# A change to a kernel

A Trainium2 kernel in raw Bass. Each change is traced through the code before it is run; then its result is given, and at the end why.

## The inputs

From the reference program:

~~~python
kernel_name = 'mk_lm_tower_d2_tok_ids256_r4_8cbc64'
~~~

The reference program's inputs, by name, type and shape:

~~~text
x: int32 [1, 2048]
L0_tok_leaf_ids: int32 [2048, 8]
L0_tok_op_ids: int32 [2048, 7]
L0_tok_comp_emb: float32 [256, 64]
L0_tok_op_emb: float32 [64, 64]
L0_tok_W_bin: float32 [192, 64]
L0_tok_b_bin: float32 [64]
L0_tok_gamma: float32 [64]
L0_tok_beta: float32 [64]
L0_attn_Wq: float32 [4, 64, 64]
L0_attn_Wk: float32 [4, 64, 64]
L0_attn_Wv: float32 [4, 64, 64]
L0_attn_Wo: float32 [4, 64, 64]
L0_attn_bo: float32 [4, 64]
L0_attn_g1: float32 [4, 64]
L0_attn_b1: float32 [4, 64]
L0_attn_W1: float32 [4, 64, 256]
L0_attn_bf1: float32 [4, 256]
L0_attn_W2: float32 [4, 256, 64]
L0_attn_bf2: float32 [4, 64]
L0_attn_g2: float32 [4, 64]
L0_attn_b2: float32 [4, 64]
L0_ffn_ln_w: float32 [64]
L0_ffn_ln_b: float32 [64]
L0_ffn_W: float32 [64, 64]
L0_ffn_b: float32 [64]
L1_attn_w_qkv: float32 [64, 192]
L1_attn_w_proj: float32 [64, 64]
L1_attn_b_proj: float32 [64]
L1_attn_slopes: float32 [8]
L1_ffn_gamma: float32 [64]
L1_ffn_beta: float32 [64]
L1_ffn_Wr: float32 [64, 8]
L1_ffn_br: float32 [8]
L1_ffn_W1: float32 [8, 64, 128]
L1_ffn_b1: float32 [8, 128]
L1_ffn_W2: float32 [8, 128, 64]
L1_ffn_b2: float32 [8, 64]
~~~

## The kernel

This version passes the check below. Parts that the changes do not touch are left out, as marked.

~~~python
from contextlib import ExitStack
import concourse.bass as bass
from concourse import mybir
import numpy as np
P = 128
D = 64
S = 2048
HALVES = 2
COLS = S // HALVES
CH = 512
NCH = COLS // CH
NB = COLS // P
NG = 4
GC = COLS // NG
NT = S // P
HEADS = 8
DH = D // HEADS
LAYERS = 4
FF = 256
ITERS = 30
E = 8
HID = 128
LEAVES = 8
SLOTS = 16
EPS = 1e-5
NORM_GAIN = 100.0
HOT_BUFS = 4
# ... lines 28 to 31 left out
ALU = mybir.AluOpType
ACT = mybir.ActivationFunctionType
AX = mybir.AxisListType
WEIGHTS = [
# ... lines 36 to 43 left out
CONSTS = [
# ... lines 45 to 48 left out
LAYER_A = [("wqv", 2 * P), ("wk", P), ("wo", D), ("g1", 1), ("b1", 1), ("bo", 1)]
LAYER_B = [("w1", HALVES * FF), ("w2", 2 * D), ("bf1", 2), ("bf2", 1), ("g2", 1), ("b2", 1)]
def offsets(table):
    out, at = {}, 0
    for name, width in table:
        out[name] = (at, width)
        at += width
    return out, at
W_AT, W_N = offsets(WEIGHTS)
C_AT, C_N = offsets(CONSTS)
A_AT, A_N = offsets(LAYER_A)
B_AT, B_N = offsets(LAYER_B)
LATE = W_AT["dec_q"][0]
def build(nc, token_idx, id_table, weights, consts, layer_a, layer_b, out):
    ctx = ExitStack()
    with ctx:
        def sb(name, shape, dt=F32):
            return ctx.enter_context(nc.sbuf_tensor(name, shape, dt))
        def sem(name):
            return ctx.enter_context(nc.semaphore(name))
# ... lines 69 to 72 left out
        def W(name):
            at, n = W_AT[name]
            return wt[:, at:at + n]
        def C(name):
            at, n = C_AT[name]
            return ct[:, at:at + n]
        def A(name):
            at, n = A_AT[name]
            return la[:, at:at + n]
        def B(name):
            at, n = B_AT[name]
            return lb[:, at:at + n]
        def big(name):
            return sb(name, [P, COLS])
        def chunk(t, c):
            return t[:, c * CH:(c + 1) * CH]
        def group(t, g):
            return t[:, g * GC:(g + 1) * GC]
        ps = ctx.enter_context(nc.psum_tensor("ps", [P, 8, CH], F32))
# ... lines 92 to 118 left out
        def view(k, inner=None):
            t = space[:, k, :]
            return t if inner is None else t.rearrange("p (n w) -> p n w", w=inner)
# ... lines 122 to 130 left out
        squares = big("squares")
# ... lines 132 to 135 left out
        v_tok = view(2, D)
        q_max = sb("q_max", [P, NT, HEADS])
        q_sh = view(3, D)
        q_e = view(4, D)
        q_sum = sb("q_sum", [P, NT, HEADS])
        q_inv = sb("q_inv", [P, NT, HEADS])
        q_n = view(5, D)
        q_T = view(6)
# ... lines 144 to 150 left out
        mix = sb("mix", [P, P])
        act_h = sb("act_h", [P, 4, CH])
        f_state = view(0)
        f_tanh = view(1)
        f_mid = view(2)
        f_gate = view(4)
        f_wt = sb("f_wt", [P, P])
        f_w = sb("f_w", [P, P])
        f_sumsq = sb("f_sumsq", [P, NG, 4])
        f_rstd_sb = sb("f_rstd_sb", [P, NG, 4])
        minus_half = sb("minus_half", [P, 4])
        f_squares = sb("f_squares", [P, NT, D + 1])
        f_tok = view(5)
        f_c = sb("f_c", [P, 1])
        f_c_gain = sb("f_c_gain", [P, 1])
        dq = view(0)
        dk = view(1)
        dqd = view(2)
        q_heads = sb("q_heads", [P, 2, HALVES, HEADS, 2 * P])
        kd_tok = view(3, D)
        dv_tok = view(4, D)
        pick_b = sb("pick_b", [P, E * P], BF16)
        slope_neg = sb("slope_neg", [P, 1])
        row_neg = sb("row_neg", [P, D])
        heads_neg = sb("heads_neg", [P, HEADS])
        q_decay = sb("q_decay", [P, P])
        k_decay = sb("k_decay", [P, D])
        block_decay = sb("block_decay", [P, 1])
        decay = sb("decay", [P, HEADS, P])
        updates = view(5, D)
        state = view(6, D)
        state_rows = sb("state_rows", [P, NT, D])
        scored = act_h
        d_out = view(7)
        xn = view(0)
        logits = sb("logits", [P, NT, E])
        top = sb("top", [P, NT, 8])
        top_i = sb("top_i", [P, NT, 8], U32)
        top_f = sb("top_f", [P, NT, 2])
        gap = sb("gap", [P, NT])
        gap_e = sb("gap_e", [P, NT])
        den = sb("den", [P, NT])
        w_1 = sb("w_1", [P, NT])
        w_2 = sb("w_2", [P, NT])
        pick_1 = sb("pick_1", [P, NT, E])
        pick_2 = sb("pick_2", [P, NT, E])
        share_1 = sb("share_1", [P, NT, E])
        share_2 = sb("share_2", [P, NT, E])
        share = sb("share", [P, NT, E])
        share_rest = sb("share_rest", [P, NB, HALVES * E])
        share_parts = sb("share_parts", [P, NB, 3, HALVES * E], BF16)
        share_T = view(1).bitcast(BF16)[:, 0:COLS]
        share_w = view(2, CH)
        y_part = view(3, CH)
        out_tok = view(4, P)
        weights_in = sem("weights_in")
        late_weights_in = sem("late_weights_in")
        row_stats = sem("row_stats")
        rows_summed = sem("rows_summed")
        hn_ready = sem("hn_ready")
        consts_in = sem("consts_in")
        idx_in = sem("idx_in")
        ids_in = sem("ids_in")
        layer_a_in = sem("layer_a_in")
        layer_b_in = sem("layer_b_in")
        pool_zeroed = sem("pool_zeroed")
        slopes_ready = sem("slopes_ready")
        decay_masked = sem("decay_masked")
        v_heads_ready = sem("v_heads_ready")
        d_stated = sem("d_stated")
        vec_order = sem("vec_order")
        act_order = sem("act_order")
        pe_prep = sem("pe_prep")
        vec_prep = sem("vec_prep")
        act_prep = sem("act_prep")
        ids_wide_ps = sem("ids_wide_ps")
        ids_wide_sb = sem("ids_wide_sb")
        onehot_ready = sem("onehot_ready")
        tree_sq = sem("tree_sq")
        tree_var = sem("tree_var")
        tree_rstd = sem("tree_rstd")
        tree_node = sem("tree_node")
        ln_in = sem("ln_in")
        ln_centered = sem("ln_centered")
        ln_squared = sem("ln_squared")
        ln_var = sem("ln_var")
        ln_rstd = sem("ln_rstd")
        qv_ready = sem("qv_ready")
        k_ready = sem("k_ready")
# ... lines 240 to 261 left out
        f_state_ready = sem("f_state_ready")
        f_tanh_ready = sem("f_tanh_ready")
        f_mid_ready = sem("f_mid_ready")
        f_gate_ready = sem("f_gate_ready")
        f_squared = sem("f_squared")
        f_rstd = sem("f_rstd")
        f_centred = sem("f_centred")
        f_mapped = sem("f_mapped")
        f_summed = sem("f_summed")
# ... lines 271 to 273 left out
        d_qk_ps = sem("d_qk_ps")
        d_kv_ps = sem("d_kv_ps")
        d_q_ready = sem("d_q_ready")
        d_k_ready = sem("d_k_ready")
        d_kv_ready = sem("d_kv_ready")
        d_heads_ready = sem("d_heads_ready")
        d_upd_ps = sem("d_upd_ps")
        d_state_ready = sem("d_state_ready")
        d_scores = sem("d_scores")
# ... lines 283 to 285 left out
        d_proj = sem("d_proj")
# ... lines 287 to 302 left out
            def __init__(self, eng, s):
                self.eng, self.s, self.n, self.loop = eng, s, 0, None
            def did(self, ins):
                ins.then_inc(self.s, 1)
                self.n += 1
            def wait(self):
                n = self.n
                if self.loop is not None:
                    i, base, per = self.loop
                    n = i * per + n
                self.eng.wait_ge(self.s, n)
            def enter(self, i, per):
                self.loop = (i, self.n, per)
            def leave(self, count):
                _, base, per = self.loop
                assert self.n - base == per, self.n - base
                self.n = base + per * count
                self.loop = None
        UNITS = [(1, k, c) for k in range(4) for c in range(NCH)] \
            + [(2, k, c) for k in range(2) for c in range(NCH)] + [(3, 0, c) for c in range(NCH)]
        OP_SLOT = {1: LEAVES, 2: LEAVES + 4, 3: LEAVES + 6}
        KEEP_SLOT = SLOTS - 1
        LEAF_STEPS = [(n, half) for n, u in enumerate(UNITS) if u[0] == 1 for half in range(HALVES)]
        UPPER = [(n, half) for n, u in enumerate(UNITS) if u[0] > 1 for half in range(HALVES)]
        STEPS = len(LEAF_STEPS) + len(UPPER) // 3
        UPPER_FROM = len(LEAF_STEPS) // HALVES
        def sources(step):
            if step < len(LEAF_STEPS):
                n, half = LEAF_STEPS[step]
                _, k, c = UNITS[n]
                return [(slot, half, c) for slot in (2 * k, 2 * k + 1, OP_SLOT[1] + k)]
            q = 3 * (step - len(LEAF_STEPS))
            return [(OP_SLOT[UNITS[n][0]] + UNITS[n][1], half, UNITS[n][2]) for n, half in UPPER[q:q + 3]]
        def steps_for(n):
            return HALVES * (n + 1) if n < UPPER_FROM else len(LEAF_STEPS) + (HALVES * (n - UPPER_FROM) + 1) // 3 + 1
        def hot_row(n, half, row):
            if n < UPPER_FROM:
                return onehot[:, (HALVES * n + half) % HOT_BUFS, row, :]
            return upper_hot[:, HALVES * (n - UPPER_FROM) + half, :]
        def bank(n):
            return ps[:, n, :]
        SUM_BANKS = 3
        def sum_bank(n):
            return bank((3, 4, 7)[n % SUM_BANKS])
        def centred(g):
            return ps[:, g, 0:GC]
        def mapped(g):
            return ps[:, (g + NG - 1) % NG, GC:2 * GC]
        def runs(s, back, ending, t):
            return back > t if ending else not (isinstance(s, int) and s < back)
        block = ctx.enter_context(nc.Block())
# ... lines 354 to 373 left out
        def _(pool):
# ... lines 375 to 378 left out
            nc.gpsimd.memset(mix[:, :], 0.0).then_inc(pool_zeroed, 1)
            nc.gpsimd.memset(state_rows[:, :, :], 0.0).then_inc(pool_zeroed, 1)
            for h in range(HEADS):
                pool.wait_ge(act_prep, h + 3)
# ... lines 383 to 385 left out
            nc.gpsimd.memset(minus_half[:, :], -0.5).then_inc(pool_order, 1)
            nc.gpsimd.memset(f_squares[:, :, D:D + 1], EPS * D).then_inc(pool_order, 1)
            pool.wait_ge(pool_order, 2)
            with pool.Fori(0, ITERS) as i:
                for g in range(NG):
                    pool.wait_ge(f_summed, i * NG + (g + 1))
                    nc.gpsimd.tensor_tensor(f_rstd_sb[:, g, :], f_sumsq[:, g, :], minus_half[:, :], ALU.pow).then_inc(f_rstd, 1)
        @block.tensor
        def _(pe):
            def mm(o, l, r, start=True, stop=True, **kw):
                return nc.tensor.matmul(o, l, r, start=start, stop=stop, **kw)
            pe.wait_ge(weights_in, 16)
# ... lines 398 to 418 left out
            def spread(g):
                if g >= 1:
                    pe.wait_ge(ids_wide_sb, g)
                for b, (slot, half, c) in enumerate(sources(g)):
                    last = mm(bank(b), ident_b[:, half * SLOTS + slot:half * SLOTS + slot + 1].broadcast_to([P, P]), chunk(ids_T, c))
                last.then_inc(ids_wide_ps, 1)
            def passes(n):
                level = UNITS[n][0]
                out = []
                if level == 1:
                    out = [(part[:, v, side * D:(side + 1) * D], 2 * side + v)
                           for part in (leaf_hi, leaf_mid, leaf_lo) for side in range(2) for v in range(2)]
                return out + [(op_hm[:, :], 4), (op_lo[:, :], 4)]
            def gather(n, some, ending):
                for q, (part, row) in enumerate(some):
                    for half in range(HALVES):
                        last = mm(sum_bank(n)[half * D:(half + 1) * D, :], part, hot_row(n, half, row),
                                  UNITS[n][0] == 1 and not ending and q == 0, ending and q == len(some) - 1,
                                  skip_group_check=True)
                        if ending and q == len(some) - 1:
                            last.then_inc(rows_summed, 1)
            def variance(n):
                pe.wait_ge(tree_sq, n + 1)
                mm(bank(5 + n % 2), C("mean"), squares[:, (n % 2) * CH:(n % 2 + 1) * CH]).then_inc(tree_var, 1)
            for g in range(HALVES):
                spread(g)
# ... lines 445 to 469 left out
            def centre(n, c):
                pe.wait_ge(ln_in, n * NCH + (c + 1))
                mm(bank(c), C("center"), chunk(x, c)).then_inc(ln_centered, 1)
            def mean_square(n, c):
                pe.wait_ge(ln_squared, n * NCH + (c + 1))
                mm(bank(2 + c), C("mean"), chunk(squares, c)).then_inc(ln_var, 1)
            def ln(n):
                for c in range(NCH):
                    centre(n, c)
                for c in range(NCH):
                    mean_square(n, c)
            ln(0)
            ln(1)
            with pe.Fori(0, LAYERS) as i:
# ... lines 484 to 500 left out
                def turn_queries(c):
                    pe.wait_ge(q_normed, i * NCH + (c + 1))
                    for j in range(4 * c, 4 * c + 4):
                        last = nc.tensor.transpose(ps[:, 4 + c, (j % 4) * P:(j % 4 + 1) * P],
                                                   q_n[:, 2 * j:2 * j + 2, :].rearrange("p h d -> p (h d)"), C("ident"))
                    last.then_inc(q_turned, 1)
# ... lines 507 to 521 left out
                mm(ps[0:D, 2, 0:D], ctx_T[:, :], A("wo"))
                mm(ps[D:P, 2, 0:D], ctx_T[:, :], A("wo")).then_inc(mix_ps, 1)
                turn_queries(1)
                pe.wait_ge(mix_ready, i + 1)
# ... lines 526 to 531 left out
                def up(u):
                    c, half, m = ups[u]
                    if u % 4 == 0:
                        pe.wait_ge(hn_ready, i * 2 * NCH + (NCH + c + 1))
                    if u >= 4:
                        pe.wait_ge(gelu_ready, i * len(ups) + (u - 3))
                    mm(bank(4 + u % 4), B("w1")[:, (half * 2 + m) * P:(half * 2 + m + 1) * P], chunk(hn, c)).then_inc(up_ready, 1)
                def down_pair(u):
                    pe.wait_ge(gelu_ready, i * len(ups) + (u + 2))
                    for v in (u, u + 1):
                        c, half, m = ups[v]
                        last = mm(ps[half * D:(half + 1) * D, c, :], B("w2")[:, m * D:(m + 1) * D], act_h[:, v % 4, :],
                                  m == 0, m == 1)
                        last.then_inc(down_ready, 1)
# ... lines 546 to 558 left out
            for g in range(NG):
                pe.wait_ge(f_state_ready, g // 2 + 1)
                mm(bank(4 + g)[:, 0:GC], C("ident"), group(f_state, g)).then_inc(f_turned, 1)
            def slot(s, t, ending=False):
                if runs(s, 1, ending, t):
                    g = (t - 1) % NG
                    pe.wait_ge(f_gate_ready, s)
                    for k in range(2):
                        j = 2 * g + k
                        last = mm(centred(g)[:, k * P:(k + 1) * P], f_gate[:, j * P:(j + 1) * P], C("center"))
                    last.then_inc(f_centred, 1)
                    if runs(s, 2, ending, t):
                        pe.wait_ge(f_squared, s - 1)
                    for k in range(2):
                        j = 2 * g + k
                        last = mm(mapped(g)[:, k * P:(k + 1) * P], f_gate[:, j * P:(j + 1) * P], f_w[:, :])
                    last.then_inc(f_mapped, 1)
                if runs(s, 3, ending, t):
                    g = (t - 3) % NG
                    pe.wait_ge(f_scaled, s - 2)
                    for k in range(2):
                        j = 2 * g + k
                        last = nc.tensor.transpose(bank(4 + g)[:, k * P:(k + 1) * P], f_tok[:, j * P:(j + 1) * P], C("ident"))
                    last.then_inc(f_turned, 1)
            for t in range(NG):
                slot(t, t)
            with pe.Fori(1, ITERS) as i:
                for t in range(NG):
                    slot(i * NG + t, t)
            for t in range(3):
                slot(ITERS * NG + t, t, True)
            ln(N9 + 1)
            pe.wait_ge(late_weights_in, 16)
            for c in range(NCH):
                pe.wait_ge(hn_ready, 2 * LAYERS * NCH + (c + 1))
                mm(bank(c), W("dec_q"), chunk(hn, c)).then_inc(d_qk_ps, 1)
                for j in range(4 * c, 4 * c + 4):
                    last = mm(ps[:, 4 + j // 2, (j % 2) * 2 * P:(j % 2 + 1) * 2 * P], hn[:, j * P:(j + 1) * P], W("dec_kv"))
                    if j % 2 == 1:
                        last.then_inc(d_kv_ps, 1)
            for c in range(NCH):
                mm(bank(2 + c), W("dec_k"), chunk(hn, c)).then_inc(d_qk_ps, 1)
            pe.wait_ge(d_kv_ready, 4)
            for n in range(NT):
                mm(ps[0:D, 4 + n // 8, (n % 8) * D:(n % 8 + 1) * D], kd_tok[:, n, :], dv_tok[:, n, :])
                last = mm(ps[D:P, 4 + n // 8, (n % 8) * D:(n % 8 + 1) * D], kd_tok[:, n, :], dv_tok[:, n, :])
            last.then_inc(d_upd_ps, 1)
            score_units = [(j, g, half) for j in range(NB) for g in range(2) for half in range(HALVES)]
            def score(u):
                j, g, half = score_units[u]
                quarter = j // 2
                if u % 8 < 4:
                    pe.wait_ge(d_heads_ready, quarter * HALVES * HEADS + (u % 8 + 1) * 4)
                if u >= 4:
                    pe.wait_ge(d_scored, u - 3)
                rhs = q_heads[:, quarter % 2, half, 4 * g:4 * g + 4, (j % 2) * P:(j % 2 + 1) * P]
                mm(bank(u % 4), dk[:, j * P:(j + 1) * P], rhs).then_inc(d_scores, 1)
            def spend_pair(u):
                j, g, _ = score_units[u]
                o = [ps[half * D:(half + 1) * D, 6 + j // 4, (j % 4) * P:(j % 4 + 1) * P] for half in range(HALVES)]
                pe.wait_ge(d_scored, u + 2)
                for h in range(4):
                    for half in range(HALVES):
                        last = mm(o[half], v_heads[:, 2 * j + half, (4 * g + h) * D:(4 * g + h + 1) * D],
                                  scored[:, (u + half) % 4, h * P:(h + 1) * P], g == 0 and h == 0, False)
                        if h == 3:
                            last.then_inc(d_block_out, 1)
                if g == 1:
                    if j == 0:
                        pe.wait_ge(d_state_ready, 2)
                    for half in range(HALVES):
                        mm(o[half], state_rows[:, 2 * j + half, :], dqd[:, j * P:(j + 1) * P], False, True).then_inc(d_stated, 1)
            pe.wait_ge(d_k_ready, NCH)
            score(0)
            score(1)
            for u in range(0, len(score_units), 2):
                if u + 2 < len(score_units):
                    score(u + 2)
                    score(u + 3)
                if u == 0:
                    pe.wait_ge(v_heads_ready, 2)
                spend_pair(u)
            for c in range(NCH):
                pe.wait_ge(d_out_sb, c + 1)
                mm(bank(c), W("dec_proj"), chunk(d_out, c)).then_inc(d_proj, 1)
            ln(N9 + 2)
            ln(N9 + 3)
            pe.wait_ge(hn_ready, (2 * LAYERS + 2) * NCH)
            for j in range(NB):
                last = mm(bank(4)[:, j * 2 * E:(j + 1) * 2 * E], xn[:, j * P:(j + 1) * P], W("moe_wr"))
            last.then_inc(logits_ps, 1)
            units = [(e, c, half) for e in range(E) for c in range(NCH) for half in range(HALVES)]
            def up(u):
                e, c, half = units[u]
                if u >= 4:
                    pe.wait_ge(m_gelu, u - 3)
                mm(bank(u % 4), W("moe_w1")[:, (half * E + e) * P:(half * E + e + 1) * P], chunk(xn, c)).then_inc(m_up, 1)
            up(0)
            up(1)
            up(2)
            pe.wait_ge(share_ready, 1)
            for j in range(NB):
                last = nc.tensor.transpose(ps[:, 5, :].bitcast(BF16)[0:3 * 2 * E, j * P:(j + 1) * P],
                                           share_parts[:, j, :, :].rearrange("p k e -> p (k e)"), ident_b[:, :])
            last.then_inc(share_turned, 1)
            pe.wait_ge(share_T_ready, 2)
            for u in range(len(units)):
# ... lines 666 to 675 left out
                pe.wait_ge(m_gelu, u + 1)
                last = mm(ps[half * D:(half + 1) * D, 4 + v % 2, :], W("moe_w2")[:, e * D:(e + 1) * D], act_h[:, u % 4, :])
                if half == 1:
                    last.then_inc(m_down, 1)
            for c in range(NCH):
                pe.wait_ge(m_added, (E - 1) * NCH + c + 1)
                for j in range(4 * c, 4 * c + 4):
                    last = nc.tensor.transpose(ps[:, c, (j % 4) * P:(j % 4 + 1) * P], hres[:, j * P:(j + 1) * P], C("ident"))
                last.then_inc(final_turned, 1)
        @block.scalar
        def _(act):
            order = Order(act, act_order)
            A_ = nc.scalar.activation
# ... lines 689 to 694 left out
            order.wait()
            A_(tab_rstd[:, :], tab_rstd[:, :], ACT.Exp, scale=-0.5).then_inc(act_prep, 1)
            act.wait_ge(pe_prep, 4)
            act.wait_ge(vec_prep, 3)
            A_(ids_T[0:HALVES * SLOTS, :], ps[:, 3, :].bitcast(BF16)[0:HALVES * SLOTS, :], ACT.Copy).then_inc(act_prep, 1)
            def widen(g):
                act.wait_ge(ids_wide_ps, g + 1)
                if g >= 2:
                    act.wait_ge(onehot_ready, g - 1)
                A_(ids_wide[:, g % 2, :, :], ps[:, 0:3, :], ACT.Copy).then_inc(ids_wide_sb, 1)
            def root_mean(n):
                act.wait_ge(rows_summed, HALVES * (n + 1))
                if n >= 2:
                    act.wait_ge(tree_var, n - 1)
                sq = squares[:, (n % 2) * CH:(n % 2 + 1) * CH]
                A_(sq, sum_bank(n), ACT.Square, bias=tree_bias[:, 0:1]).then_inc(tree_sq, 1)
            def root_rest(n):
                lg = logs[:, (n % 2) * CH:(n % 2 + 1) * CH]
                act.wait_ge(tree_var, n + 1)
                order.did(A_(lg, bank(5 + n % 2), ACT.Ln, bias=eps_col[:, 0:1]))
                if n >= 2:
                    act.wait_ge(tree_node, n - 1)
                order.wait()
                A_(rstd[:, (n % 2) * CH:(n % 2 + 1) * CH], lg, ACT.Exp, scale=-0.5).then_inc(tree_rstd, 1)
            decays = [(decay[:, h, :], C("diff"), heads_neg[:, h:h + 1]) for h in range(HEADS)] \
                + [(q_decay[:, :], C("pos_row"), slope_neg[:, 0:1]), (k_decay[:, :], row_neg[:, :], C("pos_left")),
# ... lines 721 to 723 left out
            for n in range(len(UNITS)):
# ... lines 725 to 733 left out
                for dst, src, scale in decays[2 * (n - 5):2 * (n - 4)] if n >= 5 else []:
                    A_(dst, src, ACT.Exp, scale=scale).then_inc(act_prep, 1)
            root_rest(len(UNITS) - 1)
            def ln_square(n, c):
                act.wait_ge(ln_centered, n * NCH + (c + 1))
                A_(chunk(squares, c), bank(c), ACT.Square).then_inc(ln_squared, 1)
            def ln_root(n, c):
                act.wait_ge(ln_var, n * NCH + (c + 1))
                order.did(A_(chunk(logs, c), bank(2 + c), ACT.Ln, bias=eps_col[:, 0:1]))
                order.wait()
                A_(chunk(rstd, c), chunk(logs, c), ACT.Exp, scale=-0.5).then_inc(ln_rstd, 1)
            def ln(n):
                for c in range(NCH):
                    ln_square(n, c)
                for c in range(NCH):
                    ln_root(n, c)
            ln(0)
            ln(1)
            with act.Fori(0, LAYERS) as i:
# ... lines 753 to 757 left out
                for c in range(NCH):
                    for b in range(2 * c, 2 * c + 2):
                        act.wait_ge(q_shifted, i * 4 + (b + 1))
                        A_(v_tok[:, 4 * b:4 * b + 4, :], bank(4 + b).rearrange("p (n w) -> p n w", n=4)[:, :, D:2 * D],
                           ACT.Copy).then_inc(v_tok_ready, 1)
                    A_(q_e[:, 8 * c:8 * c + 8, :], q_sh[:, 8 * c:8 * c + 8, :], ACT.Exp).then_inc(q_exped, 1)
                for c in range(NCH):
                    act.wait_ge(k_turned, i * NCH + (c + 1))
                    A_(k_tok[:, 4 * c:4 * c + 4, :], bank(2 + c).rearrange("p (j w) -> p j w", j=4),
                       ACT.Copy).then_inc(k_tok_ready, 1)
                for c in range(NCH):
                    act.wait_ge(q_turned, i * NCH + (c + 1))
                    A_(chunk(q_T, c), bank(4 + c), ACT.Copy).then_inc(q_T_ready, 1)
                ln(i * 2 + 2)
                act.wait_ge(layer_b_in, i * 16 + 16)
                for u in range(8):
# ... lines 774 to 776 left out
                    m = u // 2 % 2
                    A_(act_h[:, u % 4, :], bank(4 + u % 4), ACT.Gelu, bias=B("bf1")[:, m:m + 1]).then_inc(gelu_ready, 1)
                nc.scalar.preload_act_table_set(log_exp)
                for c in range(NCH):
# ... lines 781 to 783 left out
            nc.scalar.preload_act_table(ACT.Silu)
            def slot(s, t, ending=False):
                if runs(s, 1, ending, t):
                    g = (t - 1) % NG
                    act.wait_ge(f_mid_ready, s)
                    A_(group(f_gate, g), group(f_mid, g), ACT.Silu, scale=1.0 / NORM_GAIN).then_inc(f_gate_ready, 1)
                if not ending:
                    act.wait_ge(f_turned, s + 1)
                    A_(group(f_tanh, t), bank(4 + t)[:, 0:GC], ACT.Tanh, bias=f_c[:, 0:1], scale=1.0 / NORM_GAIN).then_inc(f_tanh_ready, 1)
                if runs(s, 1, ending, t):
                    g = (t - 1) % NG
                    act.wait_ge(f_centred, s)
                    A_(f_squares[:, 4 * g:4 * g + 4, 0:D].rearrange("p (j h) d -> p j h d", h=HALVES),
                       centred(g).rearrange("p (j h d) -> p j h d", j=2, h=HALVES),
                       ACT.Square).then_inc(f_squared, 1)
            for t in range(NG):
                slot(t, t)
            with act.Fori(1, ITERS) as i:
                for t in range(NG):
                    slot(i * NG + t, t)
            for t in range(3):
                slot(ITERS * NG + t, t, True)
            nc.scalar.preload_act_table_set(log_exp)
            ln(2 + 2 * LAYERS)
            for c in range(NCH):
                act.wait_ge(d_qk_ps, c + 1)
                A_(chunk(dq, c), bank(c), ACT.Copy, scale=DH ** -0.5).then_inc(d_q_ready, 1)
            for c in range(NCH):
                act.wait_ge(d_qk_ps, NCH + c + 1)
                A_(chunk(dk, c), bank(2 + c), ACT.Copy).then_inc(d_k_ready, 1)
            act.wait_ge(d_q_ready, NCH)
            for quarter in range(NB // 2):
                if quarter >= 2:
                    act.wait_ge(d_scores, (quarter - 1) * 8)
                for g, half in ((0, 0), (0, 1), (1, 0), (1, 1)):
                    for h in range(4 * g, 4 * g + 4):
                        m = half * HEADS + h
                        A_(q_heads[:, quarter % 2, half, h, :], dq[:, quarter * 2 * P:(quarter + 1) * 2 * P], ACT.Copy,
                           scale=C("head_mask")[:, m:m + 1]).then_inc(d_heads_ready, 1)
            for c in range(NCH):
                act.wait_ge(d_stated, (c + 1) * NB)
                A_(chunk(d_out, c), bank(6 + c), ACT.Copy).then_inc(d_out_sb, 1)
            ln(3 + 2 * LAYERS)
            ln(4 + 2 * LAYERS)
            act.wait_ge(gap_ready, 1)
            A_(gap_e[:, :], gap[:, :], ACT.Exp).then_inc(gap_exped, 1)
            for u in range(E * NCH * HALVES):
                e, v = u // (NCH * HALVES), u // HALVES
                act.wait_ge(m_up, u + 1)
                if u >= 4 and u % 2 == 0:
                    act.wait_ge(m_down, v - 1)
                A_(act_h[:, u % 4, :], bank(u % 4), ACT.Gelu, bias=W("moe_b1")[:, e:e + 1]).then_inc(m_gelu, 1)
                if u % 2 == 1:
                    act.wait_ge(share_w_ps, v + 1)
                    if v >= 2:
                        act.wait_ge(m_added, v - 1)
                    A_(share_w[:, v % 2, :], bank(6 + v % 2), ACT.Copy).then_inc(share_w_ready, 1)
            for c in range(NCH):
                act.wait_ge(final_turned, c + 1)
                A_(out_tok[:, 4 * c:4 * c + 4, :], bank(c).rearrange("p (j w) -> p j w", j=4), ACT.Copy).then_inc(final_tok, 1)
        @block.vector
        def _(dve):
            order = Order(dve, vec_order)
            V = nc.vector
            def TT(o, a, b, op):
                return V.tensor_tensor(o, a, b, op)
            def TS(o, a, s1, s2, op0, op1):
                return V.tensor_scalar(o, a, s1, s2, op0, op1)
            def STT(o, a, s, b, op0, op1):
                return V.scalar_tensor_tensor(out=o, in0=a, scalar=s, in1=b, op0=op0, op1=op1)
            order.did(V.memset(eps_col[:, :], EPS))
# ... lines 855 to 867 left out
            order.wait()
            last = TT(comp_n[:, 0, :], comp_n[:, 0, :], W("tok_beta_row"), ALU.add)
            order.did(last)
            TT(comp_n[:, 1, :], comp_n[:, 1, :], W("tok_beta_row"), ALU.add).then_inc(vec_prep, 1)
            order.wait()
            dve.wait_ge(consts_in, 16)
# ... lines 874 to 923 left out
            def normal(n):
                level, k, c = UNITS[n]
                dve.wait_ge(tree_rstd, n + 1)
                o = chunk(norm_tmp, n % 2)
                r = chunk(rstd, n % 2)
                order.did(STT(o, sum_bank(n), tree_bias[:, 0:1], r, ALU.add, ALU.mult))
                order.wait()
                dst = node1[k] if level == 1 else node2[k] if level == 2 else hres
                TS(chunk(dst, c), o, W("tok_gamma"), W("tok_beta"), ALU.mult, ALU.add).then_inc(tree_node, 1)
            for g in range(HALVES):
                compare(g)
# ... lines 935 to 959 left out
            order.wait()
            TS(f_c_gain[:, :], f_c[:, :], NORM_GAIN, None, ALU.mult, ALU.bypass).then_inc(vec_prep, 1)
            def ln(n, c, dst, inc, gamma=None, beta=None, plus=None, post=None):
                dve.wait_ge(ln_rstd, n * NCH + (c + 1))
                if gamma is None and plus is None:
                    TT(chunk(dst, c), bank(c), chunk(rstd, c), ALU.mult).then_inc(inc, 1)
                    return
                order.did(TT(chunk(norm_tmp, c), bank(c), chunk(rstd, c), ALU.mult))
                order.wait()
                if plus is not None:
                    TT(chunk(dst, c), chunk(norm_tmp, c), chunk(plus, c), ALU.add).then_inc(inc, 1)
                else:
                    TS(chunk(dst, c), chunk(norm_tmp, c), gamma, beta, ALU.mult, ALU.add).then_inc(inc, 1)
            for c in range(NCH):
                ln(0, c, x, ln_in, plus=C("pe"))
            def residual(c, src):
                order.did(TT(chunk(hres, c), chunk(hres, c), src, ALU.add))
                order.wait()
                V.tensor_copy(chunk(x, c), chunk(hres, c)).then_inc(ln_in, 1)
            def layer(i, last=False):
                dve.wait_ge(layer_a_in, i * 16 + 16)
                for c in range(NCH):
# ... lines 982 to 999 left out
                for c in range(NCH):
# ... lines 1001 to 1005 left out
                    order.wait()
                    TT(q_n[:, t, :].rearrange("p n (h d) -> p n h d", h=HEADS),
                       q_e[:, t, :].rearrange("p n (h d) -> p n h d", h=HEADS),
                       q_inv[:, t, :].unsqueeze(3).broadcast_to([P, 8, HEADS, DH]), ALU.mult).then_inc(q_normed, 1)
                dve.wait_ge(k_exped, i * NCH + NCH)
                TT(k_half[:, :], k_sums[:, 0:1], k_sums[:, 1:2], ALU.add).then_inc(k_summed, 1)
                dve.wait_ge(ctx_ready, i * 2 + 2)
                dve.wait_ge(pool_zeroed, 2)
                TT(ctx_T[:, :], ps[:, 0, 0:D], C("head_block"), ALU.mult).then_inc(ctx_masked, 1)
                dve.wait_ge(k_total, i + 1)
                order.did(V.reciprocal(k_inv[:, :], bank(1)[:, 0:1]))
                order.wait()
                dve.wait_ge(mix_ps, i + 1)
                order.did(TS(mix[0:D, 0:D], ps[0:D, 2, 0:D], k_inv[0:D, 0:1], DH ** -0.5, ALU.mult, ALU.mult))
                order.wait()
                TS(mix[D:P, D:P], ps[D:P, 2, 0:D], k_inv[D:P, 0:1], DH ** -0.5, ALU.mult, ALU.mult).then_inc(mix_ready, 1)
                for c in range(NCH):
                    dve.wait_ge(attn_ready, i * NCH + (c + 1))
                    STT(chunk(x, c), bank(6 + c), A("bo"), chunk(x, c), ALU.add, ALU.add).then_inc(ln_in, 1)
                dve.wait_ge(layer_b_in, i * 16 + 16)
                for c in range(NCH):
                    ln(i * 2 + 2, c, hn, hn_ready, gamma=B("g2"), beta=B("b2"))
                for c in range(NCH):
                    dve.wait_ge(down_ready, i * 8 + (4 * c + 4))
                    dve.wait_ge(ln_in, (i * 2 + 3) * NCH)
                    layer_out = STT(chunk(x, c), bank(c), B("bf2"), chunk(x, c), ALU.add, ALU.add)
                    if last:
                        order.did(layer_out)
                        order.wait()
                        residual(c, chunk(x, c))
                    else:
                        layer_out.then_inc(ln_in, 1)
            with dve.Fori(0, LAYERS - 1) as i:
                order.enter(i, 16)
                layer(i)
            order.leave(LAYERS - 1)
            layer(LAYERS - 1, True)
            N9 = 1 + 2 * LAYERS
            dve.wait_ge(pool_order, 2)
            for c in range(NCH):
                dve.wait_ge(ln_rstd, N9 * NCH + (c + 1))
                order.did(TT(chunk(norm_tmp, c), bank(c), chunk(rstd, c), ALU.mult))
                order.wait()
                TS(chunk(f_state, c), chunk(norm_tmp, c), NORM_GAIN, f_c_gain[:, 0:1], ALU.mult, ALU.subtract).then_inc(f_state_ready, 1)
            def slot(s, t, ending=False):
                if runs(s, 2, ending, t):
                    g = (t - 2) % NG
                    dve.wait_ge(f_rstd, s - 1)
                    dve.wait_ge(f_mapped, s - 1)
                    TT(group(f_tok, g).rearrange("p (j h d) -> p j h d", j=2, h=HALVES),
                       mapped(g).rearrange("p (j h d) -> p j h d", j=2, h=HALVES),
                       f_rstd_sb[:, g, :].rearrange("p (j h) -> p j h", j=2).unsqueeze(3).broadcast_to([P, 2, HALVES, D]), ALU.mult).then_inc(f_scaled, 1)
                if not ending:
                    dve.wait_ge(f_tanh_ready, s + 1)
                    STT(group(f_mid, t), bank(4 + t)[:, 0:GC], f_c_gain[:, 0:1], group(f_tanh, t), ALU.add, ALU.add).then_inc(f_mid_ready, 1)
                if runs(s, 1, ending, t):
                    g = (t - 1) % NG
                    dve.wait_ge(f_squared, s)
                    V.tensor_reduce(f_sumsq[:, g, :], f_squares[:, 4 * g:4 * g + 4, :], AX.X, ALU.add).then_inc(f_summed, 1)
            for t in range(NG):
                slot(t, t)
            with dve.Fori(1, ITERS) as i:
                for t in range(NG):
                    slot(i * NG + t, t)
            for t in range(3):
                slot(ITERS * NG + t, t, True)
            for c in range(NCH):
                dve.wait_ge(f_turned, ITERS * NG + 2 * c + 2)
                for g in (2 * c, 2 * c + 1):
                    order.did(TS(group(norm_tmp, g), bank(4 + g)[:, 0:GC], 1.0 / NORM_GAIN, f_c[:, 0:1], ALU.mult, ALU.add))
                order.wait()
                residual(c, chunk(norm_tmp, c))
            for c in range(NCH):
                ln(N9 + 1, c, hn, hn_ready)
            dve.wait_ge(act_prep, 13)
            for b in range(4):
                dve.wait_ge(d_kv_ps, b + 1)
                kv = bank(4 + b).rearrange("p (n w) -> p n w", n=4)
                order.did(TT(kd_tok[:, 4 * b:4 * b + 4, :], kv[:, :, 0:D],
                             k_decay[:, :].unsqueeze(1).broadcast_to([P, 4, D]), ALU.mult))
                V.tensor_copy(dv_tok[:, 4 * b:4 * b + 4, :], kv[:, :, D:2 * D]).then_inc(d_kv_ready, 1)
            dve.wait_ge(pool_zeroed, 3)
            dve.wait_ge(d_kv_ready, 4)
            for part in range(2):
                t = slice(part * NB, part * NB + NB)
                V.tensor_copy(v_heads[:, t, :].rearrange("p n (h w) -> p n h w", h=HEADS)[:, :, :, 0:DH],
                              dv_tok[:, t, :].rearrange("p n (h d) -> p n h d", h=HEADS)).then_inc(v_heads_ready, 1)
            dve.wait_ge(d_q_ready, NCH)
            order.did(TT(dqd[:, :].rearrange("p (j t) -> p j t", j=NB), dq[:, :].rearrange("p (j t) -> p j t", j=NB),
                         q_decay[:, :].unsqueeze(1).broadcast_to([P, NB, P]), ALU.mult))
            dve.wait_ge(d_upd_ps, 1)
            order.did(TT(updates[:, :, :], ps[:, 4:6, :].rearrange("p b (n d) -> p (b n) d", d=D),
                         C("head_block").unsqueeze(1).broadcast_to([P, NT, D]), ALU.mult))
            order.did(V.memset(state[:, 0, :], 0.0))
            order.wait()
            tiles = [2 * j + half for half in range(HALVES) for j in range(NB)]
            for s in range(1, NT):
                order.did(STT(state[:, s, :], state[:, s - 1, :], block_decay[:, 0:1], updates[:, tiles[s - 1], :],
                              ALU.mult, ALU.add))
                order.wait()
            for half in range(HALVES):
                rows = slice(half * D, (half + 1) * D)
                V.tensor_copy(state_rows[rows, :, :].rearrange("p (j h) d -> p j h d", h=HALVES)[:, :, half, :],
                              state[rows, half * NB:(half + 1) * NB, :]).then_inc(d_state_ready, 1)
            dve.wait_ge(decay_masked, HEADS)
            for u in range(2 * NT):
                g = u // 2 % 2
                dve.wait_ge(d_scores, u + 1)
                if u >= 4:
                    dve.wait_ge(d_block_out, u - 3)
                TT(scored[:, u % 4, :], bank(u % 4), decay[:, 4 * g:4 * g + 4, :].rearrange("p h t -> p (h t)"),
                   ALU.mult).then_inc(d_scored, 1)
            for c in range(NCH):
                dve.wait_ge(d_proj, c + 1)
                order.did(TS(chunk(norm_tmp, c), bank(c), W("dec_b"), None, ALU.add, ALU.bypass))
                order.wait()
                residual(c, chunk(norm_tmp, c))
            for c in range(NCH):
                ln(N9 + 2, c, x, ln_in)
            for c in range(NCH):
                ln(N9 + 3, c, xn, hn_ready, gamma=W("moe_gamma"), beta=W("moe_beta"))
            dve.wait_ge(logits_ps, 1)
            order.did(TT(logits[:, :, :], bank(4)[:, 0:NT * E].rearrange("p (n e) -> p n e", e=E),
                         W("moe_br")[:, 0:E].unsqueeze(1).broadcast_to([P, NT, E]), ALU.add))
            order.wait()
            for n in range(NT):
                order.did(V.max(top[:, n, :], logits[:, n, :]))
            order.wait()
            for n in range(NT):
                order.did(V.max_index(top_i[:, n, :], top[:, n, :], logits[:, n, :]))
            TT(gap[:, :], top[:, :, 1], top[:, :, 0], ALU.subtract).then_inc(gap_ready, 1)
# ... lines 1137 to 1142 left out
            dve.wait_ge(gap_exped, 1)
            order.did(TS(den[:, :], gap_e[:, :], 1.0, None, ALU.add, ALU.bypass))
            order.wait()
            order.did(V.reciprocal(w_1[:, :], den[:, :]))
# ... lines 1147 to 1151 left out
            order.wait()
            order.did(TT(share[:, :, :], share_1[:, :, :], share_2[:, :, :], ALU.add))
            order.wait()
            whole = share[:, :, :].rearrange("p (j h) e -> p j (h e)", h=HALVES)
# ... lines 1156 to 1165 left out
            dve.wait_ge(share_T_ready, 1)
            V.tensor_copy(share_T[0:3 * 2 * E, :], ps[:, 5, :].bitcast(BF16)[0:3 * 2 * E, :]).then_inc(share_T_ready, 1)
            for v in range(E * NCH):
                e, c = v // 2, v % 2
# ... lines 1170 to 1173 left out
                if v >= 2:
                    dve.wait_ge(m_added, v - 1)
                TT(chunk(hres, c), chunk(hres, c), y_part[:, v % 2, :], ALU.add).then_inc(m_added, 1)
def pack(table, columns, n):
    at, width = offsets(table)
    out = np.zeros(n + (P, width), np.float32)
    for name, (a, w) in at.items():
        v = np.asarray(columns[name])
        out[..., a:a + w] = v
    return out
def twice(v):
    return np.concatenate([v, v]).reshape(P, 1)
def diagonal(*blocks):
    a, b = blocks
    out = np.zeros(a.shape[:-2] + (P, a.shape[-1] + b.shape[-1]), np.float32)
    out[..., :D, :a.shape[-1]] = a
    out[..., D:, a.shape[-1]:] = b
    return out
# ... lines 1192 to 1219 left out
def kernel(**inputs):
# ... lines 1221 to 1255 left out
    for half in range(HALVES):
        up[half * D:(half + 1) * D, half] = moe["W1"].transpose(1, 0, 2)
    w["moe_w1"] = up.reshape(P, HALVES * E * HID)
    def column(v):
        return np.concatenate([v, v], 1)[:, :, None]
# ... lines 1261 to 1279 left out
    args = [nc.dram_tensor(name, v.shape, mybir.dt.from_np(v.dtype), kind="ExternalInput").ap() for name, v in arrays.items()]
    out = nc.dram_tensor("out", (1, S, D), F32, kind="ExternalOutput").ap()
# ... lines 1282 to 1285 left out
~~~

## The check

Each version is built for the chip and then run in the instruction-level simulator with its race detector on. The run must end, and the outputs must be finite and agree with the reference within bounds. A version can fail by a data race, a semaphore race, a deadlock, NaN or inf, wrong values, a read of memory that it has not written, or a refusal by the build. The simulator fills memory that was never written with NaN and refuses most reads of bytes that still belong to an earlier tile.

## Change 1, to the kernel above

~~~diff
--- before.py
+++ after.py
@@ -609,6 +609,8 @@
                 quarter = j // 2
                 if u % 8 < 4:
                     pe.wait_ge(d_heads_ready, quarter * HALVES * HEADS + (u % 8 + 1) * 4)
+                if u % 16 == 0:
+                    pe.wait_ge(d_k_ready, u // 16 + 1)
                 if u >= 4:
                     pe.wait_ge(d_scored, u - 3)
                 rhs = q_heads[:, quarter % 2, half, 4 * g:4 * g + 4, (j % 2) * P:(j % 2 + 1) * P]
@@ -623,12 +625,12 @@
                                   scored[:, (u + half) % 4, h * P:(h + 1) * P], g == 0 and h == 0, False)
                         if h == 3:
                             last.then_inc(d_block_out, 1)
-                if g == 1:
-                    if j == 0:
-                        pe.wait_ge(d_state_ready, 2)
-                    for half in range(HALVES):
-                        mm(o[half], state_rows[:, 2 * j + half, :], dqd[:, j * P:(j + 1) * P], False, True).then_inc(d_stated, 1)
-            pe.wait_ge(d_k_ready, NCH)
+                if g == 1 and j >= NB // 2:
+                    state_terms(j)
+            def state_terms(j):
+                for half in range(HALVES):
+                    mm(ps[half * D:(half + 1) * D, 6 + j // 4, (j % 4) * P:(j % 4 + 1) * P], state_rows[:, 2 * j + half, :],
+                       dqd[:, j * P:(j + 1) * P], False, True).then_inc(d_stated, 1)
             score(0)
             score(1)
             for u in range(0, len(score_units), 2):
@@ -638,6 +640,10 @@
                 if u == 0:
                     pe.wait_ge(v_heads_ready, 2)
                 spend_pair(u)
+                if u == 16:
+                    pe.wait_ge(d_state_ready, 2)
+                    for j in range(NB // 2):
+                        state_terms(j)
             for c in range(NCH):
                 pe.wait_ge(d_out_sb, c + 1)
                 mm(bank(c), W("dec_proj"), chunk(d_out, c)).then_inc(d_proj, 1)
@@ -805,21 +811,33 @@
                 slot(ITERS * NG + t, t, True)
             nc.scalar.preload_act_table_set(log_exp)
             ln(2 + 2 * LAYERS)
-            for c in range(NCH):
+            def queries(c):
                 act.wait_ge(d_qk_ps, c + 1)
                 A_(chunk(dq, c), bank(c), ACT.Copy, scale=DH ** -0.5).then_inc(d_q_ready, 1)
-            for c in range(NCH):
+            def keys(c):
                 act.wait_ge(d_qk_ps, NCH + c + 1)
                 A_(chunk(dk, c), bank(2 + c), ACT.Copy).then_inc(d_k_ready, 1)
+            def heads(quarter, g, half):
+                for h in range(4 * g, 4 * g + 4):
+                    m = half * HEADS + h
+                    A_(q_heads[:, quarter % 2, half, h, :], dq[:, quarter * 2 * P:(quarter + 1) * 2 * P], ACT.Copy,
+                       scale=C("head_mask")[:, m:m + 1]).then_inc(d_heads_ready, 1)
+            queries(0)
+            act.wait_ge(d_q_ready, 1)
+            heads(0, 0, 0)
+            heads(0, 0, 1)
+            queries(1)
+            keys(0)
+            heads(0, 1, 0)
+            heads(0, 1, 1)
+            keys(1)
             act.wait_ge(d_q_ready, NCH)
-            for quarter in range(NB // 2):
+            for quarter in range(1, NB // 2):
                 if quarter >= 2:
                     act.wait_ge(d_scores, (quarter - 1) * 8)
-                for g, half in ((0, 0), (0, 1), (1, 0), (1, 1)):
-                    for h in range(4 * g, 4 * g + 4):
-                        m = half * HEADS + h
-                        A_(q_heads[:, quarter % 2, half, h, :], dq[:, quarter * 2 * P:(quarter + 1) * 2 * P], ACT.Copy,
-                           scale=C("head_mask")[:, m:m + 1]).then_inc(d_heads_ready, 1)
+                for g in range(2):
+                    for half in range(HALVES):
+                        heads(quarter, g, half)
             for c in range(NCH):
                 act.wait_ge(d_stated, (c + 1) * NB)
                 A_(chunk(d_out, c), bank(6 + c), ACT.Copy).then_inc(d_out_sb, 1)
@@ -1048,6 +1066,13 @@
                 order.wait()
                 TS(chunk(f_state, c), chunk(norm_tmp, c), NORM_GAIN, f_c_gain[:, 0:1], ALU.mult, ALU.subtract).then_inc(f_state_ready, 1)
             def slot(s, t, ending=False):
+                if not ending:
+                    dve.wait_ge(f_tanh_ready, s + 1)
+                    STT(group(f_mid, t), bank(4 + t)[:, 0:GC], f_c_gain[:, 0:1], group(f_tanh, t), ALU.add, ALU.add).then_inc(f_mid_ready, 1)
+                if runs(s, 1, ending, t):
+                    g = (t - 1) % NG
+                    dve.wait_ge(f_squared, s)
+                    V.tensor_reduce(f_sumsq[:, g, :], f_squares[:, 4 * g:4 * g + 4, :], AX.X, ALU.add).then_inc(f_summed, 1)
                 if runs(s, 2, ending, t):
                     g = (t - 2) % NG
                     dve.wait_ge(f_rstd, s - 1)
@@ -1055,13 +1080,6 @@
                     TT(group(f_tok, g).rearrange("p (j h d) -> p j h d", j=2, h=HALVES),
                        mapped(g).rearrange("p (j h d) -> p j h d", j=2, h=HALVES),
                        f_rstd_sb[:, g, :].rearrange("p (j h) -> p j h", j=2).unsqueeze(3).broadcast_to([P, 2, HALVES, D]), ALU.mult).then_inc(f_scaled, 1)
-                if not ending:
-                    dve.wait_ge(f_tanh_ready, s + 1)
-                    STT(group(f_mid, t), bank(4 + t)[:, 0:GC], f_c_gain[:, 0:1], group(f_tanh, t), ALU.add, ALU.add).then_inc(f_mid_ready, 1)
-                if runs(s, 1, ending, t):
-                    g = (t - 1) % NG
-                    dve.wait_ge(f_squared, s)
-                    V.tensor_reduce(f_sumsq[:, g, :], f_squares[:, 4 * g:4 * g + 4, :], AX.X, ALU.add).then_inc(f_summed, 1)
             for t in range(NG):
                 slot(t, t)
             with dve.Fori(1, ITERS) as i:
@@ -1097,16 +1115,7 @@
             order.did(TT(updates[:, :, :], ps[:, 4:6, :].rearrange("p b (n d) -> p (b n) d", d=D),
                          C("head_block").unsqueeze(1).broadcast_to([P, NT, D]), ALU.mult))
             order.did(V.memset(state[:, 0, :], 0.0))
-            order.wait()
             tiles = [2 * j + half for half in range(HALVES) for j in range(NB)]
-            for s in range(1, NT):
-                order.did(STT(state[:, s, :], state[:, s - 1, :], block_decay[:, 0:1], updates[:, tiles[s - 1], :],
-                              ALU.mult, ALU.add))
-                order.wait()
-            for half in range(HALVES):
-                rows = slice(half * D, (half + 1) * D)
-                V.tensor_copy(state_rows[rows, :, :].rearrange("p (j h) d -> p j h d", h=HALVES)[:, :, half, :],
-                              state[rows, half * NB:(half + 1) * NB, :]).then_inc(d_state_ready, 1)
             dve.wait_ge(decay_masked, HEADS)
             for u in range(2 * NT):
                 g = u // 2 % 2
@@ -1115,6 +1124,15 @@
                     dve.wait_ge(d_block_out, u - 3)
                 TT(scored[:, u % 4, :], bank(u % 4), decay[:, 4 * g:4 * g + 4, :].rearrange("p h t -> p (h t)"),
                    ALU.mult).then_inc(d_scored, 1)
+                if 1 <= u + 1 < NT:
+                    order.wait()
+                    order.did(STT(state[:, u + 1, :], state[:, u, :], block_decay[:, 0:1], updates[:, tiles[u], :], ALU.mult, ALU.add))
+                elif u + 1 == NT:
+                    order.wait()
+                    for half in range(HALVES):
+                        rows = slice(half * D, (half + 1) * D)
+                        V.tensor_copy(state_rows[rows, :, :].rearrange("p (j h) d -> p j h d", h=HALVES)[:, :, half, :],
+                                      state[rows, half * NB:(half + 1) * NB, :]).then_inc(d_state_ready, 1)
             for c in range(NCH):
                 dve.wait_ge(d_proj, c + 1)
                 order.did(TS(chunk(norm_tmp, c), bank(c), W("dec_b"), None, ALU.add, ALU.bypass))
~~~

### Trace

1. Hunks, in order.
 - PE `score`: adds `if u % 16 == 0: pe.wait_ge(d_k_ready, u // 16 + 1)`. Touches `dk` and score banks 0 to 3.
 - PE `spend_pair`: the state matmuls stay inline only for `j >= NB // 2`. A helper `state_terms(j)` writes banks 6 and 7 and increments `d_stated`. The up-front `pe.wait_ge(d_k_ready, NCH)` is removed.
 - PE loop: after `spend_pair(16)`, waits `d_state_ready` 2, then runs `state_terms(0..3)`.
 - ACT: `queries`, `keys` and `heads` are interleaved for quarter 0. Touches banks 0 to 3, `dq`, `dk`, `q_heads`, `d_q_ready`, `d_k_ready`, `d_heads_ready`.
 - DVE `slot`: the `f_scaled` product moves behind `f_mid` and the reduce.
 - DVE decoder: the 15-step recurrence over `state` and the two `state_rows` copies move into the score loop.

2. `dk` reads. Is a key chunk read before it is written? `score_units` has 8*2*2 = 32 entries, so u = 0..15 covers j = 0..3, columns 0 to 511, chunk 0. u = 16..31 covers j = 4..7, chunk 1. u = 0 waits `d_k_ready` 1, which `keys(0)` gives; u = 16 waits 2, which `keys(1)` gives. Both are ACT increments in program order, so each data read is covered.

3. The removed wait also guarded PSUM. `score(u)` writes `bank(u % 4)`. Previous readers on ACT: `queries(0)` reads bank 0, `queries(1)` bank 1, `keys(0)` bank 2, `keys(1)` bank 3. The new ACT order is `queries(0)`, `heads(0,0,0)`, `heads(0,0,1)`, `queries(1)`, `keys(0)`, `heads(0,1,0)`, `heads(0,1,1)`, `keys(1)`. `d_heads_ready` passes 4, 8, 12, 16 at the four `heads` calls.
 - u = 0, bank 0: waits `d_heads_ready` 4 and `d_k_ready` 1, both after `queries(0)`.
 - u = 1, bank 1: PE has already met `d_k_ready` 1, and `keys(0)` stands behind `queries(1)` on ACT's strict FIFO queue.
 - u = 2, bank 2: `d_k_ready` 1 is the completion of the read itself.
 - u = 3, bank 3: `u % 8 < 4`, so the wait is `d_heads_ready` 0 + 4*4 = 16. No `d_k_ready` wait applies, since 3 % 16 is not 0, and no `d_scored` wait, since 3 < 4.

4. Does anything else place `score(3)` after `keys(1)`? The sixteenth head copy is the last one of `heads(0,1,1)`, and `keys(1)` is issued only after it. PE reaches `score(3)` in the loop's first trip, before the `v_heads_ready` wait and before `spend_pair(0)`. PE's earlier waits, `d_upd_ps`'s producer chain and `d_kv_ready`, come from DVE and say nothing of ACT's `keys(1)`. The wait `d_k_ready` 2 first occurs at `score(16)`. So `mm(bank(3), ...)` and `A_(chunk(dk, 1), bank(3), ACT.Copy)` can become runnable at the same moment, with nothing between them. One writes and the other reads all 128 partitions of bank 3. The Trainium skill's PSUM page says that a TensorE write and a ScalarE read in one bank and quadrant at once is a collision and that the hardware does not arbitrate. This is a data race; besides, chunk 1 of `dk` could take scores instead of keys.

5. `state_terms(0..3)` timing. Is a partial sum lost? In `spend_pair`, the flag is `g == 0 and h == 0` for every j, each into bank 6 for j = 0..3. The PSUM page states that `first_mm` clears the written bits of the whole 2 KiB bank on the quadrants written. The start at j = 3 therefore clears the bits over the columns of j = 0, 1, 2. Formerly each state matmul ran before the next j's start, so it added. Now `state_terms(0)`, `(1)`, `(2)` run after u = 16, past j = 3's start, with start False, and they overwrite the sums of those columns. Only j = 3 accumulates. For j = 4..7 in bank 7 the terms still run inline before the next start. So on the chip 3 of 8 blocks on each half lose their within-block part: a second fault, reached later than step 4.

6. `d_state_ready` cycle? DVE copies `state_rows` after its multiply at u = 15. The multiplies for u = 0..15 need scores 1 to 16 and `d_block_out` up to 12, none of which needs state terms. PE waits `d_state_ready` only after `spend_pair(16)`, which needs `d_scored` 18; DVE reaches that with `d_scores` 18 and `d_block_out` 14. Closed: no deadlock. `d_stated` reaches 8 after the four deferred terms and 16 at the end, matching `(c + 1) * NB`.

7. Recurrence: u = 0 makes `state[1]` from `state[0]` and `tiles[0]`; u = 14 makes `state[15]`. Each is preceded by `order.wait()`, so the memset and the previous step are complete. At u = 15 the wait covers the last step before the copies. The index set 1..15 equals the removed one.

8. ACT `heads(0, ...)` reads `dq` columns 0 to 255, in chunk 0, behind `act.wait_ge(d_q_ready, 1)`. Quarter 1 reads to column 511, and quarters 2 and 3 read chunk 1, behind `d_q_ready` 2. Closed. `q_heads` reuse keeps the `d_scores` wait for quarters 2 and 3.

9. DVE `slot` reorder: could it hang? At slot s the scale needs `f_rstd` s-1, fed by the reduce of slot s-1 (group s-2), and `f_mapped` s-1. `f_mid` needs `f_tanh_ready` s+1, from `f_turned` s+1, from PE slot s-1 on `f_scaled` s-3, which is DVE slot s-2. For s = 4: `f_turned` 5 from PE slot 3, `f_scaled` 1 from DVE slot 2. No cycle.

10. Does the later scale expose PSUM? Scale at slot s reads bank (s+1) % 4, and PE next starts that bank with `centred` at slot s+2. PE slot s+1 ends by waiting `f_scaled` s-1, which is this very scale. Closed. `f_sumsq[:, g]` is rewritten at slot s after DVE has seen `f_rstd` s-2, beyond the s-4 that it needs.

11. Forecast. Two faults were traced: the unordered bank 3 access between `score(3)` and `keys(1)`, and the later overwriting of bank 6 sums after j = 3's start. The first is met earlier, and on every schedule no semaphore orders the two. The race detector is expected to report it before outputs are compared.

Verdict before the run: it fails with a data race (chance of passing: 2 in 100).

### Result

The version failed with a data race.

~~~text
PsumBankConflict: PSUM bank conflict (core 0): PE WRITE(ps) and the earlier Activation READ(ps) both use PSUM bank 3, partitions 0-31, and nothing orders them: the earlier instruction is Activation instruction #603 and engine PE is only synchronized with Activation instructions through #602.
Prior Instruction I-1859 : ACT Activation wait:S[d_qk_ps]>=4 out=[dt.float32@space_set+1536:[[8192, 128], [1, 512]]] in=[dt.float32@ps_set+1536:[[4096, 128], [1, 512]], 0, 1, 0] func=ActivationFunctionType.Copy  update:S[d_k_ready]++1
Current Instruction I-960 :  PE Matmult wait:S[d_heads_ready]>=16 out=[dt.float32@ps_set+1536:[[4096, 128], [1, 512]]] in=[dt.float32@q_heads_set+3072:[[8192, 128], [256, 4], [1, 128]], dt.float32@space_set+1024:[[8192, 128], [1, 128]]] start_tensor_calc=True stop_tensor_calc=True tile_size=(128, 128) tile_position=(0, 0)  update:S[d_scores]++1
~~~

## Why change 1 failed

Another version passed the same check. Against the failing version (the hunks that bear on the fault; 5 others are left out):

~~~diff
--- before.py
+++ after.py
@@ -609,8 +611,8 @@
                 quarter = j // 2
                 if u % 8 < 4:
                     pe.wait_ge(d_heads_ready, quarter * HALVES * HEADS + (u % 8 + 1) * 4)
-                if u % 16 == 0:
-                    pe.wait_ge(d_k_ready, u // 16 + 1)
+                if u in (0, 3):
+                    pe.wait_ge(d_k_ready, 1 if u == 0 else NCH)
                 if u >= 4:
                     pe.wait_ge(d_scored, u - 3)
                 rhs = q_heads[:, quarter % 2, half, 4 * g:4 * g + 4, (j % 2) * P:(j % 2 + 1) * P]
@@ -828,9 +836,9 @@
             heads(0, 0, 1)
             queries(1)
             keys(0)
+            keys(1)
             heads(0, 1, 0)
             heads(0, 1, 1)
-            keys(1)
             act.wait_ge(d_q_ready, NCH)
             for quarter in range(1, NB // 2):
                 if quarter >= 2:
~~~

`keys(1)` now stands after the sixteen quarter-0 head copies on ACT, and it reads `bank(3)`. `score(3)` writes `bank(3)` after only `d_heads_ready` 0 + 4*4 = 16. The count of 16 comes from the last copy of `heads(0, 1, 1)`, one ACT instruction before `keys(1)`: the message has PE synchronized through #602 and names #603, I-1859, against I-960. In the first kernel, `pe.wait_ge(d_k_ready, NCH)` before `score(0)` covered this read. The change replaced it with a wait that asks for 2 only at u = 16, which covers the data in `dk` but not the release of the bank.

The repair waits `d_k_ready` NCH at u = 3, and also moves `keys(1)` ahead of `heads(0, 1, 0)`. The wait alone orders the pair. The move by itself would also put the read ahead of the sixteenth head copy (not run). Both cure it.

The rule is the message's and also the Trainium skill's PSUM page: a TensorE write and a ScalarE read in one bank and quadrant at once are not arbitrated, raise an error and can return wrong data. Nothing orders PE and ACT here, so a chip can be harmed, with wrong keys in `dk` columns 512 to 1023.

The trace in hindsight. The forecast was right. Steps 3 and 4 decided it: "the wait is `d_heads_ready` 0 + 4*4 = 16", with `keys(1)` issued after the sixteenth copy. The message gives the same bank, wait and pair. 

Step 5's second fault follows from the PSUM page's zero region: the start at j = 3 clears the bits over j = 0, 1, 2 in bank 6, so their late state terms overwrite. The run stopped earlier, so this was not run. The passing version lacks it, by hunks left out above: those terms start in bank 4, are copied to `d_state_out` and join through a second `dec_proj` matmul. The same `slot` order and state recurrence stand in the passing version, which supports steps 7, 9 and 10 in the simulator. That version does not keep the deferred state terms in bank 6. No step rested on left-out lines.

To carry over. When a whole-stage wait is split into finer ones, list every PSUM bank whose earlier reader it also released, and check that each bank's next write waits on an increment at or after that read. When a matmul is moved later in an accumulation, check which starts in its bank now come before it.
